# Fused read-modify-write for the last two expert units: residual rows gathered early, final accumulation folded with the gate, and plain scatter in place of accumulate scatter

A Trainium2 kernel in raw Bass, reviewed for correctness before it was run.

## The reference

~~~python
import numpy as np
import jax
import jax.numpy as jnp
def _softmax(x, axis=-1):
    return jax.nn.softmax(x, axis=axis)
def _gelu(x):
    return jax.nn.gelu(x, approximate=True)
def _silu(x):
    return jax.nn.silu(x)
def _sigmoid(x):
    return jax.nn.sigmoid(x)
def _layernorm(x, axis=-1, eps=1e-05):
    m = jnp.mean(x, axis=axis, keepdims=True)
    v = jnp.var(x, axis=axis, keepdims=True)
    return (x - m) / jnp.sqrt(v + eps)
def _scatter_add(tgt, idx, src, axis=0):
    return tgt.at[idx].add(src)
def _segment_sum(src, seg, n):
    return jax.ops.segment_sum(src, seg, n)
kernel_name = 'mk_adaln_d1_jaxref_r4_3e8f2e'
def setup_inputs(seed: int=0):
    np.random.seed(seed)
    _w = jnp.asarray
    def _L0_attn_setup():
        import jax, jax.numpy as jnp
        import numpy as np
        from jax import lax
        def _causal_depthwise_conv(x, conv_w, conv_b):
            K = conv_w.shape[-1]
            xc = jnp.transpose(x, (0, 2, 1))
            xc = jnp.pad(xc, ((0, 0), (0, 0), (K - 1, 0)))
            D = xc.shape[1]
            y = lax.conv_general_dilated(xc, conv_w, window_strides=(1,), padding='VALID', dimension_numbers=('NCH', 'OIH', 'NCH'), feature_group_count=D)
            y = y + conv_b[None, :, None]
            return jnp.transpose(y, (0, 2, 1))
        key = jax.random.key(seed)
        ks = jax.random.split(key, 7)
        B, L, Dm, S, K = (4, 1024, 512, 128, 4)
        s = 0.02
        x = jax.random.normal(ks[0], (B, L, Dm), dtype=jnp.float32)
        Wxproj = jax.random.normal(ks[1], (2 * S + 1, Dm), dtype=jnp.float32) * s
        Winproj = jax.random.normal(ks[2], (S, Dm), dtype=jnp.float32) * s
        Woutproj = jax.random.normal(ks[3], (Dm, S), dtype=jnp.float32) * s
        conv_w = jax.random.normal(ks[4], (Dm, 1, K), dtype=jnp.float32) * 0.5
        conv_b = jax.random.normal(ks[5], (Dm,), dtype=jnp.float32) * 0.02
        A_log = jnp.log(jnp.arange(1, S + 1, dtype=jnp.float32))
        D = jnp.ones((Dm,), dtype=jnp.float32)
        return {'x': x, 'Wxproj': Wxproj, 'Winproj': Winproj, 'Woutproj': Woutproj, 'conv_w': conv_w, 'conv_b': conv_b, 'A_log': A_log, 'D': D}
    _L0_attn_in = _L0_attn_setup()
    def _L0_ffn_setup():
        import jax, jax.numpy as jnp
        import numpy as np
        DIM = 512
        HIDDEN = 2048
        NUM_EXPERTS = 2
        BATCH, SEQ = (4, 256)
        key = jax.random.key(seed)
        k1, k2, k3, k4 = jax.random.split(key, 4)
        x = jax.random.normal(k1, (BATCH, SEQ, DIM), dtype=jnp.float32)
        w_router = jax.random.normal(k2, (NUM_EXPERTS, DIM), dtype=jnp.float32) * (1.0 / np.sqrt(DIM))
        w_fc = jax.random.normal(k3, (NUM_EXPERTS, HIDDEN, DIM), dtype=jnp.float32) * (1.0 / np.sqrt(DIM))
        w_proj = jax.random.normal(k4, (NUM_EXPERTS, DIM, HIDDEN), dtype=jnp.float32) * (1.0 / np.sqrt(HIDDEN))
        return {'x': x, 'w_router': w_router, 'w_fc': w_fc, 'w_proj': w_proj}
    _L0_ffn_in = _L0_ffn_setup()
    _L0_c = _w((lambda *s: np.random.randn(*s).astype(np.float32) * 0.05)(4, 512))
    _L0_wmod = _w((lambda *s: np.random.randn(*s).astype(np.float32) * 0.05)(512, 6 * 512) * 512 ** (-0.5))
    _d = {'L0_attn_x': _L0_attn_in['x'], 'L0_attn_Wxproj': _L0_attn_in['Wxproj'], 'L0_attn_Winproj': _L0_attn_in['Winproj'], 'L0_attn_Woutproj': _L0_attn_in['Woutproj'], 'L0_attn_conv_w': _L0_attn_in['conv_w'], 'L0_attn_conv_b': _L0_attn_in['conv_b'], 'L0_attn_A_log': _L0_attn_in['A_log'], 'L0_attn_D': _L0_attn_in['D'], 'L0_ffn_w_router': _L0_ffn_in['w_router'], 'L0_ffn_w_fc': _L0_ffn_in['w_fc'], 'L0_ffn_w_proj': _L0_ffn_in['w_proj'], 'L0_c': _L0_c, 'L0_wmod': _L0_wmod}
    _x0 = _d['L0_attn_x']
    _d['L0_attn_x'] = jax.random.normal(jax.random.fold_in(jax.random.key(seed), 1), (4, 512, 512), dtype=_x0.dtype)
    del _x0
    return _d
def reference(L0_attn_x, L0_attn_Wxproj, L0_attn_Winproj, L0_attn_Woutproj, L0_attn_conv_w, L0_attn_conv_b, L0_attn_A_log, L0_attn_D, L0_ffn_w_router, L0_ffn_w_fc, L0_ffn_w_proj, L0_c, L0_wmod):
    def _L0_attn_ref(x, Wxproj, Winproj, Woutproj, conv_w, conv_b, A_log, D):
        import jax, jax.numpy as jnp
        import numpy as np
        from jax import lax
        def _causal_depthwise_conv(x, conv_w, conv_b):
            K = conv_w.shape[-1]
            xc = jnp.transpose(x, (0, 2, 1))
            xc = jnp.pad(xc, ((0, 0), (0, 0), (K - 1, 0)))
            D = xc.shape[1]
            y = lax.conv_general_dilated(xc, conv_w, window_strides=(1,), padding='VALID', dimension_numbers=('NCH', 'OIH', 'NCH'), feature_group_count=D)
            y = y + conv_b[None, :, None]
            return jnp.transpose(y, (0, 2, 1))
        S = A_log.shape[0]
        x_conv = _causal_depthwise_conv(x, conv_w, conv_b)
        ssm_params = jnp.einsum('bld,pd->blp', x, Wxproj)
        Bmat = ssm_params[..., :S]
        Cmat = ssm_params[..., S:2 * S]
        delta = jax.nn.softplus(ssm_params[..., 2 * S:])
        A = -jnp.exp(A_log)
        deltaA = jnp.exp(A[None, None, :] * delta)
        x_state = jnp.einsum('bld,sd->bls', x_conv, Winproj)
        Bu = delta * Bmat * x_state
        def combine(c1, c2):
            a1, b1 = c1
            a2, b2 = c2
            return (a1 * a2, a2 * b1 + b2)
        _, h = lax.associative_scan(combine, (deltaA, Bu), axis=1)
        h_mod = Cmat * h
        out = jnp.einsum('bls,ds->bld', h_mod, Woutproj) + D[None, None, :] * x_conv
        return out
    def _L0_ffn_ref(x, w_router, w_fc, w_proj):
        import jax, jax.numpy as jnp
        import numpy as np
        DIM = 512
        HIDDEN = 2048
        NUM_EXPERTS = 2
        BATCH, SEQ = (4, 256)
        bsz, seq, dim = x.shape
        num_experts = w_router.shape[0]
        x_flat = x.reshape(-1, dim)
        logits = x_flat @ w_router.T
        probs = jax.nn.softmax(logits, axis=-1)
        top_idx = jnp.argmax(probs, axis=-1)
        top_weight = jnp.take_along_axis(probs, top_idx[:, None], axis=1)[:, 0]
        h = jnp.einsum('nd,ehd->enh', x_flat, w_fc)
        a = jnp.square(jnp.where(h >= 0, h, 0.5 * h))
        expert_out = jnp.einsum('enh,edh->end', a, w_proj)
        mask = (top_idx[None, :] == jnp.arange(num_experts)[:, None]).astype(x.dtype)
        out = jnp.einsum('end,en->nd', expert_out, mask * top_weight[None, :])
        return out.reshape(bsz, seq, dim)
    x = L0_attn_x
    mod = (_silu(L0_c) @ L0_wmod).reshape(L0_c.shape[0], 6, 1, -1)
    sa, ca, ga, sb, cb, gb = (mod[:, 0], mod[:, 1], mod[:, 2], mod[:, 3], mod[:, 4], mod[:, 5])
    ga = (2 * (ga >= 0) - 1) * jnp.maximum(jnp.abs(ga), 0.25)
    gb = (2 * (gb >= 0) - 1) * jnp.maximum(jnp.abs(gb), 0.25)
    h = _layernorm(x, axis=-1) * (1 + ca) + sa
    x = x + ga * _L0_attn_ref(h, L0_attn_Wxproj, L0_attn_Winproj, L0_attn_Woutproj, L0_attn_conv_w, L0_attn_conv_b, L0_attn_A_log, L0_attn_D)
    h = _layernorm(x, axis=-1) * (1 + cb) + sb
    x = x + gb * _L0_ffn_ref(h, L0_ffn_w_router, L0_ffn_w_fc, L0_ffn_w_proj)
    return x
_drawn_inputs = setup_inputs
def setup_inputs(seed=0):
    import zlib
    import numpy as np
    out = dict(_drawn_inputs(seed))
    spreads = {'L0_attn_D': (1.0, 0.6)}
    factors = {'L0_attn_Wxproj': 8.0,
     'L0_attn_Winproj': 8.0,
     'L0_attn_Woutproj': 7.459,
     'L0_attn_conv_b': 8.0,
     'L0_attn_A_log': 8.0,
     'L0_ffn_w_router': 8.0,
     'L0_ffn_w_fc': 8.0,
     'L0_ffn_w_proj': 8.0}
    for name, (base, spread) in spreads.items():
        noise = np.random.default_rng([zlib.crc32(name.encode()), seed]).standard_normal(out[name].shape)
        drawn = base * np.exp(spread * noise) if base else spread * noise
        out[name] = jnp.asarray(drawn.astype(out[name].dtype))
    for name, factor in factors.items():
        out[name] = (out[name] * factor).astype(out[name].dtype)
    return out
~~~

## The kernel before

This version passed the check below.

Parts that the change does not touch are left out, as marked.

~~~python
import concourse.bass as bass
from concourse import mybir
import numpy as np
from contextlib import ExitStack
F32 = mybir.dt.float32
F32R = mybir.dt.float32r
I32 = mybir.dt.int32
U32 = mybir.dt.uint32
ALU = mybir.AluOpType
ACT = mybir.ActivationFunctionType
P = 128
NB = 4
L = 512
DM = 512
S = 128
TAPS = 4
PAD = TAPS - 1
HID = 2048
NE = 2
TOK = NB * L
KT = DM // P
TJ = L // P
UNITS = (4, 4, 4, 3, 2)
NU = len(UNITS)
FIRST = (0, 4, 8, 12, 15)
NSUB = sum(UNITS)
WIDE = max(UNITS)
ROWS = NSUB * P
HB = 256
NHB = HID // HB
HM = HB // P
CH = 8
META = 4
XRING = 3
EPS = 1e-5
NO_TOKEN = 2 * TOK - 1
class Steps:
    def __init__(self, eng, sem):
        self.eng, self.sem, self.n = eng, sem, 0
    def mark(self, ins):
        ins.then_inc(self.sem, 1)
        self.n += 1
        return self.n
    def settle(self):
        self.eng.wait_ge(self.sem, self.n)
# ... lines 46 to 48 left out
def wait(eng, sem, count):
    if isinstance(count, int) and count <= 0:
        return
    eng.wait_ge(sem, count)
def build(nc, x, cT, wmod, wx, win, wout, conv_w, conv_b, A_log, Dvec, w_router, wffn, out):
    with ExitStack() as ctx:
        base = (nc.sbuf_base + 63) // 64 * 64
        def at(name, shape, dt, offset):
            return nc.alloc_sbuf_tensor_at(name, shape, dt, offset=base + offset)
        def sem(name):
            return ctx.enter_context(nc.semaphore(name))
        def psum(name):
            return ctx.enter_context(nc.psum_tensor(name, [P, 512], F32))
        CHB = CH * 512 * 4
        o_raw, o_whi = 0, CHB
        o_wlo = o_whi + 2 * CHB
        o_xs = o_wlo + 2 * CHB
        XSB = KT * ROWS * 4
        o_acc = o_xs + 2 * XSB
        AB = HM * WIDE * P * 4
        o_a = o_acc + NSUB * DM * 4
        o_const = o_a + 3 * AB
        raw = at("raw", [P, CH, 512], F32, o_raw)
        Whi = at("Whi", [P, 2, CH, 512], F32R, o_whi)
        Wlo = at("Wlo", [P, 2, CH, 512], F32R, o_wlo)
        XSfull = at("XSfull", [P, KT, ROWS], F32, o_xs)
        XSlo = at("XSlo", [P, KT, ROWS], F32R, o_xs)
        XShi = at("XShi", [P, KT, ROWS], F32R, o_xs + XSB)
        acc = at("acc", [P, NSUB, DM], F32, o_acc)
        ahi = at("ahi", [P, HM, WIDE * P], F32R, o_a)
        a_full = at("a_full", [P, HM, WIDE * P], F32, o_a + AB)
        alo = at("alo", [P, HM, WIDE * P], F32R, o_a + AB)
        twice_h = at("twice_h", [P, HM, WIDE * P], F32, o_a + 2 * AB)
        EARLY = CHB // (DM * 4)
        gb_row = [at(f"gb_row{n}", [P, DM], F32, (o_raw if n < 2 * EARLY else o_wlo - 2 * CHB) + n * DM * 4) for n in range(NSUB)]
        ZB = TJ * DM * 4
        res = at("res", [P, 2, TJ, DM], F32, o_whi + CHB)
        z = [at(f"z{b}", [P, TJ, DM], F32, o) for b, o in enumerate((o_wlo + CHB, o_wlo + CHB + ZB, o_raw, o_raw + ZB))]
        bc = at("bc", [P, NB, DM], F32, o_wlo + CHB)
        z2 = at("z2", [P, TJ, DM], F32, o_wlo + CHB + ZB)
        cur = [o_xs + XSB]
        limit = [o_const]
        def take(name, shape, dt=F32):
            o = cur[0]
            cur[0] += (int(np.prod(shape[1:])) * 4 + 31) // 32 * 32
            assert cur[0] <= limit[0], (name, cur[0] - limit[0])
            return at(name, shape, dt, o)
        x_in = take("x_in", [P, XRING, TJ, DM])
        eabs = take("eabs", [P, L])
        Bu = junk = eabs
        w1 = take("w1", [P, L])
        dA = w1
        lw = take("lw", [P, L])
        delta = lw
        hs = take("hs", [P, L])
        hT = [take("hT0", [P, KT, L + PAD]), at("hT1", [P, KT, L + PAD], F32, o_wlo)]
        xc = take("xc", [P, 2, KT, L])
        diag = take("diag", [P, 2, KT, P])
        wx_sb = take("wx_sb", [P, KT, 2 * S + 1])
        win_sb = take("win_sb", [P, KT, S])
        woutg = [take(f"woutg{b}", [P, DM]) for b in range(NB)]
        perm = take("perm", [P, TJ, P])
        rowT = take("rowT", [KT * NB, 3, P])
        ga_bc = at("ga_bc", [P, NB, DM], F32, o_xs)
        wm = [at(f"wm{n}", [P, KT, 512], F32, o) for n, o in enumerate((o_raw, o_raw + ZB, o_whi, o_whi + ZB, o_xs + ZB, o_xs + 2 * ZB))]
        cur[0], limit[0] = o_const, 229368 - base
        const = take
        wout_sb = const("wout_sb", [P, DM])
        ident = const("ident", [P, P])
        before = const("before", [P, P])
# ... lines 119 to 165 left out
        place_col = const("place_col", [P, TJ])
        run = const("run", [P, 1])
        posI = const("posI", [P, 2, TJ], I32)
        offI = const("offI", [P, 2, TJ], I32)
        tokbat = const("tokbat", [P, NB * TJ, 2], I32)
        tokF = const("tokF", [P, NB * TJ])
        back = const("back", [P, NB * TJ])
        blkF = const("blkF", [P, NB * TJ])
        pback = const("pback", [P, 1])
        n0f = const("n0f", [P, 1])
        n0I = const("n0I", [P, 1], I32)
        gapI = const("gapI", [P, 1], I32)
        begun = const("begun", [P, NB * TJ])
        over = const("over", [P, 3])
        total = const("total", [P, 2])
        rest = const("rest", [P, 2])
        front = const("front", [P, NU + 1])
        width = const("width", [P, NU])
        reach = const("reach", [P, NU])
        behind = const("behind", [P, NU])
        taken = const("taken", [P, NU])
        ends = const("ends", [P, NU])
        startf = const("startf", [P, NU])
        startI = const("startI", [P, NU], I32)
        pickI = const("pickI", [P, NU + 1], I32)
        meta = const("meta", [P, 2, TJ, META])
        sorted_meta = const("sorted_meta", [P, NSUB, META])
        bank = [psum(f"bank{i}") for i in range(8)]
        pT = bank[0:2]
        pB, pC, pD, pX = bank[2:6]
        pO = bank[6:8]
        hP = (bank[0:2], bank[2:4])
        yP = bank[4:8]
        ga_dram = nc.dram_tensor("ga_rows", [NB, DM], F32, kind="Internal").ap()
        gb_dram = nc.dram_tensor("gb_rows", [NB, DM], F32, kind="Internal").ap()
        wd_dram = nc.dram_tensor("router_rows", [NB, DM], F32, kind="Internal").ap()
        meta_dram = nc.dram_tensor("sorted_rows", [ROWS, META], F32, kind="Internal").ap()
        s_c = sem("c_landed")
        s_wm = [sem(f"wmod_landed{i}") for i in range(6)]
        s_small = sem("small_landed")
        s_wt = sem("mixer_weights_landed")
        s_wr = sem("router_landed")
        s_gbc = sem("ga_broadcast_landed")
        s_bc = sem("router_rows_landed")
        s_md = sem("mod_stored")
        s_x = [sem(f"x_landed{b}") for b in range(NB)]
        s_raw = [sem("raw_fc_landed"), sem("raw_proj_landed")]
        s_mt = sem("sorted_meta_landed")
        s_x2o = [sem(f"residuals_stored{b}") for b in range(NB)]
        s_sc2 = [sem(f"meta_scattered{i}") for i in range(2)]
        SC2_TOTAL = (16 * (NB // 2 * TJ + 1), 16 * NB // 2 * TJ)
        s_gr = [sem(f"gb_row_landed{n}") for n in range(NSUB)]
        s_out = sem("out_scattered")
        s_pass = sem("waits_passed")
        s_const = sem("pool_consts")
        s_dconst = sem("dve_consts")
        s_sil = sem("silu_exp_done")
        s_silu = sem("silu_ready")
        s_cols = sem("mod_columns_ready")
        s_mm = sem("mod_row_done")
        s_wdb = sem("delta_weights_ready")
        s_Dga = sem("D_ga_ready")
        s_diag = sem("diagonals_ready")
        s_wg = sem("out_weights_ready")
        s_ga = sem("ga_ready")
        s_gb = sem("gb_ready")
        s_wd = sem("router_columns_ready")
        s_sm = sem("router_sums_done")
        s_scal = sem("router_sums_ready")
        s_tr = sem("columns_turned")
        s_row = sem("turned_rows_ready")
        s_A = sem("A_exp_done")
        s_An = sem("A_ready")
        s_zz = sem("mixer_stats_ready")
        s_l0 = sem("mixer_ln_step")
        s_r0 = sem("mixer_rstd_guess")
        s_rs = sem("mixer_rstd_ready")
        s_z = sem("z_ready")
        s_zT = sem("zT_done")
        s_hT = sem("hT_ready")
# ... lines 246 to 295 left out
        s_au = sem("a_used_first_half")
        s_yy = sem("y_done")
        s_yu = sem("y_used")
        s_or = sem("out_row_ready")
        NBLK = NB * TJ
        FROM_BACK = ROWS - P
        out_bank = (pO[0], pO[1], pX, pB)
        ORDER = (1, 2, 3, 0)
# ... lines 304 to 308 left out
        def _(sp):
# ... lines 310 to 363 left out
            sp.wait_ge(s_unit, 2)
            start_row = [sp.value_load(startI[0:1, u:u + 1], min_val=0, max_val=ROWS - P * UNITS[u]) for u in range(NU)]
            for i in range(2):
                sp.wait_ge(s_sc2[i], SC2_TOTAL[i])
            for u in range(NU):
                sp.dma_start(sorted_meta[:, FIRST[u]:FIRST[u] + UNITS[u], :],
                             meta_dram[bass.ds(start_row[u], P * UNITS[u]), :].rearrange("(s p) c -> p s c", p=P)).then_inc(s_mt, 16)
            with sp.Fori(2, NHB) as hb:
                for i in range(2):
                    sp.wait_ge(s_whi, CH * (hb - 1) + 4 * i + 4)
# ... lines 374 to 376 left out
        def _(pool):
# ... lines 378 to 381 left out
            pool.memset(gap[:, :], 0.0).then_inc(s_const, 1)
            pool.iota(colidx[:, :].bitcast(I32), pattern=[[1, P]], base=0, channel_multiplier=0).then_inc(s_const, 1)
            pool.wait_ge(s_const, 6)
            pool.affine_select(out=ident[:, :], in_=ident[:, :], compare_op=ALU.not_equal, fill=1.0, base=0,
                               pattern=[[-1, P]], channel_multiplier=1).then_inc(s_const, 1)
            pool.affine_select(out=before[:, :], in_=before[:, :], compare_op=ALU.is_gt, fill=0.0, base=0,
                               pattern=[[1, P]], channel_multiplier=-1).then_inc(s_const, 1)
            pool.iota(gap[:, 1:2].bitcast(I32), pattern=[[0, 1]], base=NO_TOKEN,
                      channel_multiplier=0).then_inc(s_const, 1)
            pool.memset(meta[:, :, :, :], 0.0).then_inc(s_pad, 1)
            for u in range(NU):
                left = NSUB - FIRST[u] - UNITS[u]
                pool.memset(width[:, u:u + 1], float(UNITS[u])).then_inc(s_vec, 1)
                pool.memset(reach[:, u:u + 1], float(UNITS[u] + left)).then_inc(s_vec, 1)
                pool.memset(behind[:, u:u + 1], float(P * left)).then_inc(s_vec, 1)
            pool.wait_ge(s_const, 9)
            pool.wait_ge(s_pad, 1)
            def low(hb, c):
                pool.wait_ge(s_whi, CH * hb + c + 1)
                pool.tensor_tensor(Wlo[:, hb % 2, c, :], raw[:, c, :], Whi[:, hb % 2, c, :].bitcast(F32),
                                   ALU.subtract).then_inc(s_wlo, 1)
            for b in range(NB):
                wait(pool, s_sc2[b % 2], 16 * TJ * (b // 2))
                pool.tensor_copy(meta[:, b % 2, :, 1:3].bitcast(I32), tokbat[:, TJ * b:TJ * b + TJ, :]).then_inc(s_tid, 1)
                pool.wait_ge(s_pos, b + 1)
                pool.wait_ge(s_tw, b + 1)
                pool.wait_ge(s_tid, b + 1)
                for j in range(TJ):
                    pool.indirect_dma_start(out=meta_dram, out_offset=bass.IndirectOffsetOnAxis(ap=posI[:, b % 2, j:j + 1], axis=0),
                                            in_=meta[:, b % 2, j, :], in_offset=None).then_inc(s_sc2[b % 2], 16)
            pool.wait_ge(s_n0, 1)
            pool.indirect_dma_start(out=meta_dram, out_offset=bass.IndirectOffsetOnAxis(ap=gapI[:, 0:1], axis=0),
                                    in_=gap[:, :], in_offset=None).then_inc(s_sc2[0], 16)
            with pool.Fori(1, NHB) as hb:
                with pool.Fori(0, CH) as c:
                    low(hb, c)
            def gather_gb(n):
                pool.indirect_dma_start(out=gb_row[n][:, :], out_offset=None, in_=gb_dram,
                                        in_offset=bass.IndirectOffsetOnAxis(
                                            ap=sorted_meta[:, n, 2:3].bitcast(I32), axis=0)).then_inc(s_gr[n], 16)
            pool.wait_ge(s_md, 192)
            pool.wait_ge(s_mt, 16 * NU)
            pool.wait_ge(s_whi, CH * NHB)
            pool.wait_ge(s_wlo, CH * NHB)
            for b in range(NB):
                pool.wait_ge(s_x2o[b], 16)
            def gather_on(unit, rows):
                pool.wait_ge(s_h[0], unit + 1)
                for n in rows:
                    gather_gb(n)
            def add_rows(u):
                for n in range(FIRST[u], FIRST[u] + UNITS[u]):
                    pool.wait_ge(s_or, n + 1)
                    pool.indirect_dma_start(out=out, out_offset=bass.IndirectOffsetOnAxis(ap=sorted_meta[:, n, 1:2].bitcast(I32), axis=0),
                                            in_=acc[:, n, :], in_offset=None, bounds_check=TOK - 1, oob_is_err=False,
                                            compute_op=ALU.add).then_inc(s_out, 16)
            last = NU * (NHB - 1)
            gather_on(last - 2, range(0, 4))
            gather_on(last - 1, range(4, EARLY))
            pool.wait_ge(s_yy, NSUB * (NHB - 1))
            gather_on(last, range(EARLY, EARLY + 3))
            gather_on(last + 1, range(EARLY + 3, EARLY + 6))
            add_rows(0)
            gather_on(last + 2, range(EARLY + 6, NSUB))
            for u in range(1, NU):
                add_rows(u)
            pool.wait_ge(s_out, 16 * NSUB)
        @block.scalar
        def _(act):
            def guess1(b):
                act.wait_ge(s_zz, b + 1)
                act.activation(lnv[:, :], ve[:, :], ACT.Ln).then_inc(s_l0, 1)
                act.wait_ge(s_l0, b + 1)
                act.activation(r0[:, :], lnv[:, :], ACT.Exp, scale=-0.5).then_inc(s_r0, 1)
            def normalize1(b):
                act.wait_ge(s_rs, b + 1)
                if b >= 2:
                    act.wait_ge(s_mm, b - 1)
                for j in range(TJ):
                    act.activation(z[b][:, j, :], x_in[:, b % XRING, j, :], ACT.Identity, bias=nm[:, j:j + 1],
                                   scale=rs[:, j:j + 1]).then_inc(s_z, 1)
            def modulate1(b):
                wait(act, s_cv, KT * (b - 1))
                wait(act, s_pb, 2 * (b - 1))
                for k in range(KT):
                    act.wait_ge(s_zT, KT * b + k + 1)
                    act.activation(hT[b % 2][:, k, PAD:PAD + L], pT[k % 2][:, :], ACT.Identity,
                                   bias=cols[:, 0, k, b:b + 1], scale=cols[:, 1, k, b:b + 1]).then_inc(s_hT, 1)
            def last_tap(b):
                wait(act, s_y, TJ * (b - 1))
                for k in range(KT):
                    act.wait_ge(s_hT, KT * b + k + 1)
                    act.activation(xc[:, b % 2, k, :], hT[b % 2][:, k, PAD:PAD + L], ACT.Identity,
                                   bias=cb[:, k:k + 1], scale=cw[:, k, PAD:TAPS]).then_inc(s_y0, 1)
# ... lines 476 to 510 left out
            def place(b):
# ... lines 512 to 517 left out
                for j in range(TJ):
# ... lines 519 to 523 left out
                    for k in range(KT):
                        act.activation(XSfull[:, k, bass.ds(first[j], P)], place_bank[b][j][:, P * k:P * k + P], ACT.Identity,
                                       bias=cols[:, 4, k, b:b + 1], scale=cols[:, 3, k, b:b + 1]).then_inc(s_e0, 1)
                    if b < NB - 1:
                        act.wait_ge(s_e0, KT * (n + 1))
                        act.activation(XSfull[:, :, bass.ds(first[j] + (FROM_BACK - P * n), P)],
                                       XSfull[:, :, bass.ds(first[j], P)], ACT.Copy).then_inc(s_e1, 1)
            act.preload_act_table_set("natural_log_exp_and_others")
            act.wait_ge(s_c, 16)
# ... lines 533 to 580 left out
            act.wait_ge(s_unit, 2)
            start_row = [act.value_load(startI[0:1, u:u + 1], min_val=0, max_val=ROWS - P * UNITS[u]) for u in range(NU)]
            def high_rows(u):
                for k in range(KT):
                    act.activation(XShi[:, k, bass.ds(start_row[u], P * UNITS[u])], XSfull[:, k, bass.ds(start_row[u], P * UNITS[u])],
                                   ACT.Copy).then_inc(s_xhi, 1)
            def job(par, hb, u, between=()):
                i, w = NU * hb + u, P * UNITS[u]
                for m in range(HM):
                    act.wait_ge(s_h[m], i + 1)
# ... lines 591 to 594 left out
                for m in range(HM):
                    act.wait_ge(s_q2[m], i + 1)
                    if m < HM - 1:
                        wait(act, s_au, i)
                    else:
                        wait(act, s_yy, NSUB * hb + FIRST[u])
                    act.activation(ahi[:, m, 0:w], twice_h[:, m, 0:w], ACT.Square, scale=0.5).then_inc(s_ah[m], 1)
                    act.activation(a_full[:, m, 0:w], twice_h[:, m, 0:w], ACT.Square, scale=0.5).then_inc(s_af[m], 1)
# ... lines 603 to 608 left out
            for u in range(NU):
                job(0, 0, u, (u + 2,) if u + 2 < NU else ())
                if u == 1:
                    for b in range(NB):
# ... lines 613 to 615 left out
            def block_of_units(par, hb):
                job(par, hb, 0)
                act.wait_ge(s_yy, NSUB * hb)
                for u in range(1, NU):
                    job(par, hb, u)
                    if u in (1, 2):
                        split_half(par, hb + 1, u - 1)
            for hb in range(1, NHB - 1):
                block_of_units(hb % 2, hb)
            for u in range(NU):
                job(1, NHB - 1, u)
        @block.tensor
        def _(pe):
            def mod_columns(r):
                pe.wait_ge(s_wm[r], 16)
                if r in (2, 3):
                    pe.wait_ge(s_cols, r if r == 3 else 1)
                for m in range(KT):
                    for k in range(KT):
# ... lines 635 to 682 left out
            def skip_product(b, j):
# ... lines 684 to 696 left out
                for m in range(KT):
                    pe.matmul(out_bank[j][:, P * m:P * m + P], xc[:, b % 2, m, P * j:P * j + P], diag[:, b % 2, m, :],
                              start=(m == 0), stop=False)
            def state_output(b, j):
                pe.matmul(out_bank[j][:, :], hs[:, P * j:P * j + P], woutg[b][:, :], start=False, stop=True).then_inc(s_y, 1)
            def prefix(b):
                pe.wait_ge(s_m1, b + 1)
# ... lines 704 to 777 left out
            PARTS = ((0, 0), (0, 1), (1, 0))
            W, XS, A = (Whi, Wlo), (XShi, XSlo), (ahi, alo)
            def fc(par, hb, u, landing=False):
                i, w = NU * hb + u, P * UNITS[u]
                def body(pieces):
# ... lines 783 to 808 left out
            def proj(par, hb, u):
                i = NU * hb + u
                def body(experts):
                    for m in range(HM):
                        for s in range(UNITS[u]):
# ... lines 814 to 816 left out
                            if m == HM - 1:
                                mm.then_inc(s_yy, 1)
                        if m < HM - 1:
                            mm.then_inc(s_au, 1)
                wait(pe, s_yu, NSUB * hb + FIRST[u])
                for m in range(HM):
                    pe.wait_ge(s_al2[m], i + 1)
# ... lines 824 to 836 left out
            def proj_weights_ready(hb):
                pe.wait_ge(s_whi, CH * (hb + 1))
                pe.wait_ge(s_wlo, CH * (hb + 1))
            def rest_of_block(par, hb, last=False):
                fc(par, hb, 1)
                proj_weights_ready(hb)
# ... lines 843 to 870 left out
        def _(dve):
            own = Steps(dve, s_dve)
            def stats(rows, stt, mvt, vet, done):
                if rows is not None:
                    for j in range(TJ):
# ... lines 876 to 880 left out
                own.settle()
                dve.tensor_scalar(vet[:, :], mvt[:, :, 1], EPS, None, ALU.add).then_inc(done, 1)
            def newton(vet, guess, tmp, rst, mvt, nmt, ready):
                own.link(dve.tensor_tensor(tmp[:, :], guess[:, :], guess[:, :], ALU.mult))
# ... lines 885 to 909 left out
            def softplus_residue(b):
                dve.wait_ge(s_u, b + 1)
                dve.tensor_scalar(w1[:, :], eabs[:, :], 1.0, None, ALU.add).then_inc(s_w1, 1)
                dve.wait_ge(s_w1, 2 * b + 1)
                own.link(dve.scalar_tensor_tensor(eabs[:, :], w1[:, :], -1.0, eabs[:, :], ALU.add, ALU.subtract))
# ... lines 915 to 943 left out
            def stats2(b):
                stats(None, st2, mv2, ve2, s_ve2)
            def newton2(b):
                dve.wait_ge(s_r2, b + 1)
# ... lines 948 to 958 left out
            def margins(b):
# ... lines 960 to 965 left out
                wait(dve, s_pf, 2 * b)
                dve.tensor_scalar(m1[:, :], lg[:, :], 0.0, None, ALU.is_gt).then_inc(s_m1, 1)
                dve.scalar_tensor_tensor(al[:, :], lg[:, :], -1.0, lg[:, :], ALU.mult, ALU.max).then_inc(s_al, 1)
            def candidates(b):
# ... lines 970 to 984 left out
            def permutations(b):
                wait(dve, s_pz, TJ * b)
                for j in range(TJ):
                    dve.tensor_scalar(perm[:, j, :], colidx[:, :], place_col[:, j:j + 1], None, ALU.is_equal).then_inc(s_pm, 1)
            def positions(b):
                wait(dve, s_sc2[b % 2], 16 * TJ * (b // 2))
                dve.tensor_tensor(posI[:, b % 2, :], pos[:, :], rank[:, :], ALU.subtract).then_inc(s_pos, 1)
            def top_weight(b):
                dve.wait_ge(s_ea, b + 1)
                own.link(dve.tensor_scalar(den[:, :], eal[:, :], 1.0, None, ALU.add))
                dve.wait_ge(s_pad, 1)
                dve.reciprocal(meta[:, b % 2, :, 0:1], den[:, :].rearrange("p (j o) -> p j o", o=1)).then_inc(s_tw, 1)
            def mod_columns(r, n, one):
                o = KT * NB * (r + 1)
                dve.wait_ge(s_mm, r + 1)
                return dve.tensor_scalar(cols[:, n, :, :].rearrange("p k b -> p (k b)"), mod_bank[r][:, o:o + KT * NB], one, None, ALU.add)
            def assign_units():
                dve.wait_ge(s_vec, 3 * NU)
                own.link(dve.tensor_scalar(n0f[:, :], run[:, :], -1.0, float(TOK), ALU.mult, ALU.add))
                own.link(dve.tensor_scalar(begun[:, :], blkF[:, :], n0f[:, 0:1], None, ALU.is_lt))
                level = begun[:, :].rearrange("p (a f) -> p a f", f=4)
                own.mark(dve.tensor_reduce(total[:, 0:1], begun[:, :], mybir.AxisListType.X, ALU.add))
# ... lines 1007 to 1009 left out
                own.link(dve.scalar_tensor_tensor(rest[:, 0:1], total[:, 1:2], -4.0, total[:, 0:1], ALU.mult, ALU.add))
                own.link(dve.tensor_scalar(front[:, 3:4], rest[:, 0:1], 3.0, None, ALU.is_ge))
                own.link(dve.scalar_tensor_tensor(rest[:, 1:2], front[:, 3:4], -3.0, rest[:, 0:1], ALU.mult, ALU.add))
                own.mark(dve.tensor_scalar(front[:, 4:5], rest[:, 1:2], 1.0, None, ALU.is_ge))
                own.link(dve.tensor_scalar(front[:, 5:6], rest[:, 1:2], 2.0, None, ALU.is_ge))
                dve.tensor_scalar(pickI[:, :], front[:, :], -2.0, 2.0, ALU.mult, ALU.add).then_inc(s_unit, 1)
                own.mark(dve.tensor_tensor(startf[:, :], front[:, 0:NU], reach[:, :], ALU.mult))
# ... lines 1017 to 1022 left out
            def clamp(n, signal):
                g = cols[:, n, :, :].rearrange("p k b -> p (k b)")
                own.mark(dve.tensor_scalar(sign[:, :], g, 0.0, 2.0, ALU.is_ge, ALU.mult))
                own.link(dve.scalar_tensor_tensor(size[:, :], g, -1.0, g, ALU.mult, ALU.max))
                own.link(dve.tensor_scalar(size[:, :], size[:, :], 0.25, None, ALU.max))
                dve.scalar_tensor_tensor(g, sign[:, :], -1.0, size[:, :], ALU.add, ALU.mult).then_inc(signal, 1)
            def turned_rows(n):
# ... lines 1030 to 1032 left out
            def router_columns(n, src):
                for k in range(KT):
                    dve.tensor_scalar(wdcol[:, n, k, :], cols[:, src, k, :], wdiff[:, k:k + 1], None, ALU.mult).then_inc(s_wd, 1)
            def out_weights(b):
                dve.wait_ge(s_gbc, 16 * NB)
# ... lines 1038 to 1046 left out
            dve.wait_ge(s_sil, 1)
            own.link(dve.tensor_scalar(sct[:, :], sc[:, :], 1.0, None, ALU.add))
            own.link(dve.reciprocal(sct[:, :], sct[:, :]))
            dve.tensor_tensor(sc[:, :], c_sb[:, :], sct[:, :], ALU.mult).then_inc(s_silu, 1)
            dve.wait_ge(s_const, 9)
            own.mark(dve.tensor_copy(tokF[:, :], tokbat[:, :, 0]))
            own.link(dve.tensor_copy(colidx[:, :], colidx[:, :].bitcast(I32)))
            own.mark(dve.tensor_scalar(back[:, :], tokF[:, :], -1.0, float(ROWS - 1), ALU.mult, ALU.add))
            own.mark(dve.tensor_scalar(pback[:, :], tokF[:, 0:1], -1.0, float(P - 1), ALU.mult, ALU.add))
            own.link(dve.tensor_scalar(blkF[:, :], tokF[:, :], tokF[:, 0:1], None, ALU.subtract))
            stats1(0)
            newton1(0)
            mod_columns(0, 1, 1.0).then_inc(s_cols, 1)
            mod_columns(1, 0, 0.0).then_inc(s_cols, 1)
            dve.wait_ge(s_A, 1)
            dve.tensor_scalar(Acol[:, :], Acol[:, :], -1.0, None, ALU.mult).then_inc(s_An, 1)
            dve.wait_ge(s_wt, 48)
            for k in range(KT):
                ins = dve.tensor_scalar(wdb[:, k, :], ones[:, :], wx_sb[:, k, 2 * S:2 * S + 1], None, ALU.mult)
                if k < KT - 1:
                    own.mark(ins)
                else:
                    ins.then_inc(s_wdb, 1)
            dve.wait_ge(s_wr, 16)
# ... lines 1071 to 1076 left out
            for k in range(KT):
                dve.tensor_scalar(Dga[:, k, :], cols[:, 2, k, :], Dv[:, k:k + 1], None, ALU.mult).then_inc(s_Dga, 1)
            taps = {}
            conv(0, 0, range(KT), taps)
# ... lines 1081 to 1092 left out
            for b in range(NB):
# ... lines 1094 to 1101 left out
                if nxt:
# ... lines 1103 to 1105 left out
                    between = [lambda: conv(b + 1, 1, (2,), taps), lambda: conv(b + 1, 1, (3,), taps),
                               lambda: conv(b + 1, 2, (0,), taps), lambda: conv(b + 1, 2, (1,), taps)]
                else:
                    lows(range(4))
                for n in range(TJ):
                    residual(b, n)
                    if nxt:
                        between[n]()
                    else:
                        row_stats2(b, n)
                if nxt:
# ... lines 1117 to 1150 left out
            for j in range(TJ):
# ... lines 1152 to 1154 left out
                for k in range(KT):
                    dve.tensor_scalar(XSfull[:, k, bass.ds(first[j] + (FROM_BACK - P * n), P)], place_bank[b][j][:, P * k:P * k + P],
                                      cols[:, 3, k, b:b + 1], cols[:, 4, k, b:b + 1], ALU.mult, ALU.add).then_inc(s_e1d, 1)
            dve.tensor_scalar(gapI[:, :], tokF[:, 0:1], n0f[:, 0:1], None, ALU.add).then_inc(s_n0, 1)
            positions(b)
            top_weight(b)
            start_row = [dve.value_load(startI[0:1, u:u + 1], min_val=0, max_val=ROWS - P * UNITS[u]) for u in range(NU)]
            def low_rows(u):
                for k in range(KT):
                    dve.wait_ge(s_xhi, KT * u + k + 1)
                    dve.tensor_tensor(XSlo[:, k, bass.ds(start_row[u], P * UNITS[u])], XSfull[:, k, bass.ds(start_row[u], P * UNITS[u])],
                                      XShi[:, k, bass.ds(start_row[u], P * UNITS[u])].bitcast(F32), ALU.subtract).then_inc(s_xlo, 1)
            def twice(par, hb, u):
                i, w = NU * hb + u, P * UNITS[u]
                for m in range(HM):
                    dve.wait_ge(s_relu[m], i + 1)
                    dve.tensor_tensor(twice_h[:, m, 0:w], twice_h[:, m, 0:w], hP[(par + u) % 2][m][:, 0:w], ALU.add).then_inc(s_q2[m], 1)
            def low(hb, u):
                i, w = NU * hb + u, P * UNITS[u]
                for m in range(HM):
                    dve.wait_ge(s_af[m], i + 1)
                    dve.tensor_tensor(alo[:, m, 0:w], a_full[:, m, 0:w], ahi[:, m, 0:w].bitcast(F32),
                                      ALU.subtract).then_inc(s_al2[m], 1)
            def accumulate(mode, hb, u):
                for s in range(UNITS[u]):
                    n = FIRST[u] + s
                    dve.wait_ge(s_yy, NSUB * hb + n + 1)
                    if mode == "first":
                        dve.tensor_copy(acc[:, n, :], yP[s][:, :]).then_inc(s_yu, 1)
                    else:
                        dve.tensor_tensor(acc[:, n, :], acc[:, n, :], yP[s][:, :], ALU.add).then_inc(s_yu, 1)
            def finish_rows(u):
                if u == 0:
                    dve.wait_ge(s_mt, 16 * NU)
                for n in range(FIRST[u], FIRST[u] + UNITS[u]):
                    dve.wait_ge(s_yu, NSUB * (NHB - 1) + n + 1)
                    dve.wait_ge(s_gr[n], 16)
                    dve.scalar_tensor_tensor(acc[:, n, :], acc[:, n, :], sorted_meta[:, n, 0:1], gb_row[n][:, :], ALU.mult,
                                             ALU.mult).then_inc(s_or, 1)
            low_rows(0)
            low_rows(1)
            lows(range(4, CH))
            for u in range(NU):
                twice(0, 0, u)
                if u + 2 < NU:
                    low_rows(u + 2)
                if u > 0:
                    accumulate("first", 0, u - 1)
                low(0, u)
            def block_of_units(par, hb, mode="add"):
                twice(par, hb, 0)
                accumulate(mode, hb - 1, NU - 1)
                low(hb, 0)
                for u in range(1, NU):
                    twice(par, hb, u)
                    accumulate("add", hb, u - 1)
                    low(hb, u)
            block_of_units(1, 1, "first")
            for hb in range(2, NHB - 1):
                block_of_units(hb % 2, hb)
            twice(1, NHB - 1, 0)
            accumulate("add", NHB - 2, NU - 1)
            low(NHB - 1, 0)
            for u in range(1, NU):
                twice(1, NHB - 1, u)
                accumulate("add", NHB - 1, u - 1)
                low(NHB - 1, u)
                finish_rows(u - 1)
            accumulate("add", NHB - 1, NU - 1)
            finish_rows(NU - 1)
def kernel(**inputs):
    import concourse.bacc as bacc
    from concourse.bass_utils import run_bass_kernel_spmd as run_spmd
    a = {k.removeprefix("L0_"): np.asarray(v) for k, v in inputs.items()}
    def rows(m):
        return m.reshape(m.shape[0] // P, P, -1).transpose(1, 0, 2)
    fc = a["ffn_w_fc"].reshape(NE, NHB, HB, KT, P).transpose(1, 4, 0, 3, 2).reshape(NHB, P, CH // 2, 512)
    proj = a["ffn_w_proj"].reshape(NE, DM, NHB, HM, P).transpose(2, 4, 0, 3, 1).reshape(NHB, P, CH // 2, 512)
    arrays = {
        "x": a["attn_x"].reshape(NB, TJ, P, DM).transpose(0, 2, 1, 3),
        "cT": rows(a["c"].T).reshape(P, KT * NB),
        "wmod": a["wmod"].reshape(KT, P, 6, DM).transpose(2, 1, 0, 3),
        "wx": rows(a["attn_Wxproj"].T),
        "win": rows(a["attn_Winproj"].T),
        "wout": a["attn_Woutproj"].T,
        "conv_w": rows(a["attn_conv_w"].reshape(DM, TAPS)),
        "conv_b": a["attn_conv_b"].reshape(KT, P).T,
        "A_log": a["attn_A_log"].reshape(S, 1),
        "Dvec": a["attn_D"].reshape(KT, P).T,
        "w_router": rows(a["ffn_w_router"].T),
        "wffn": np.concatenate([fc, proj], axis=2),
    }
    arrays = {k: np.ascontiguousarray(v) for k, v in arrays.items()}
    nc = bacc.Bacc("TRN2", target_bir_lowering=False, num_devices=1)
    args = [nc.dram_tensor(k, v.shape, mybir.dt.from_np(v.dtype), kind="ExternalInput").ap() for k, v in arrays.items()]
    out = nc.dram_tensor("out", (TOK, DM), F32, kind="ExternalOutput").ap()
    build(nc, *args, out)
    r = run_spmd(nc, [arrays], core_ids=[0])
    return r.results[0]["out"].reshape(NB, L, DM)
~~~

## The change

The change shortens the tail of the expert phase. For the last two units (rows 12 to 16) the residual rows of `out` are gathered into SBUF ahead of time. The partial sum over the first seven hidden blocks is gated and added to them while the tensor engine still works. The last block's product then needs only one gated multiply straight from PSUM and one add, after which the finished rows are written with a plain scatter instead of an accumulating one. Gate rows are re-ordered in the freed weight buffers so that rows 15 and 16 arrive early.

~~~diff
--- before.py
+++ after.py
@@ -78,10 +78,13 @@
         ahi = at("ahi", [P, HM, WIDE * P], F32R, o_a)
         a_full = at("a_full", [P, HM, WIDE * P], F32, o_a + AB)
         alo = at("alo", [P, HM, WIDE * P], F32R, o_a + AB)
         twice_h = at("twice_h", [P, HM, WIDE * P], F32, o_a + 2 * AB)
-        EARLY = CHB // (DM * 4)
-        gb_row = [at(f"gb_row{n}", [P, DM], F32, (o_raw if n < 2 * EARLY else o_wlo - 2 * CHB) + n * DM * 4) for n in range(NSUB)]
+        OWN = FIRST[NU - 2]
+        def old_weights(name, i):
+            return at(name, [P, DM], F32, (o_raw if i < 2 * CHB // (DM * 4) else o_wlo - 2 * CHB) + i * DM * 4)
+        GATES = (0, 1, 2, 3, NSUB - 2, NSUB - 1, 4, 5, 6, 7, 8, 9, 10, 11, 12, 13, 14)
+        gb_row = [old_weights(f"gb_row{n}", GATES.index(n)) for n in range(NSUB)]
         ZB = TJ * DM * 4
         res = at("res", [P, 2, TJ, DM], F32, o_whi + CHB)
         z = [at(f"z{b}", [P, TJ, DM], F32, o) for b, o in enumerate((o_wlo + CHB, o_wlo + CHB + ZB, o_raw, o_raw + ZB))]
         bc = at("bc", [P, NB, DM], F32, o_wlo + CHB)
@@ -189,8 +192,10 @@
         startI = const("startI", [P, NU], I32)
         pickI = const("pickI", [P, NU + 1], I32)
         meta = const("meta", [P, 2, TJ, META])
         sorted_meta = const("sorted_meta", [P, NSUB, META])
+        own_row = [old_weights(f"own_row{n}", NSUB + n) for n in range(UNITS[NU - 2])] + \
+                  [const(f"own_row{n}", [P, DM]) for n in range(UNITS[NU - 2], NSUB - OWN)]
         bank = [psum(f"bank{i}") for i in range(8)]
         pT = bank[0:2]
         pB, pC, pD, pX = bank[2:6]
         pO = bank[6:8]
@@ -214,8 +219,11 @@
         s_x2o = [sem(f"residuals_stored{b}") for b in range(NB)]
         s_sc2 = [sem(f"meta_scattered{i}") for i in range(2)]
         SC2_TOTAL = (16 * (NB // 2 * TJ + 1), 16 * NB // 2 * TJ)
         s_gr = [sem(f"gb_row_landed{n}") for n in range(NSUB)]
+        s_own = [sem(f"own_row_landed{n}") for n in range(NSUB - OWN)]
+        s_pre = [sem(f"own_row_{what}") for what in ("scaled", "added")]
+        s_tail = sem("own_row_finished")
         s_out = sem("out_scattered")
         s_pass = sem("waits_passed")
         s_const = sem("pool_consts")
         s_dconst = sem("dve_consts")
@@ -424,28 +432,49 @@
             pool.wait_ge(s_whi, CH * NHB)
             pool.wait_ge(s_wlo, CH * NHB)
             for b in range(NB):
                 pool.wait_ge(s_x2o[b], 16)
-            def gather_on(unit, rows):
+            def gather_own(n):
+                pool.indirect_dma_start(out=own_row[n - OWN][:, :], out_offset=None, in_=out,
+                                        in_offset=bass.IndirectOffsetOnAxis(ap=sorted_meta[:, n, 1:2].bitcast(I32), axis=0),
+                                        bounds_check=TOK - 1, oob_is_err=False).then_inc(s_own[n - OWN], 16)
+            def unit_begun(unit):
                 pool.wait_ge(s_h[0], unit + 1)
-                for n in rows:
-                    gather_gb(n)
             def add_rows(u):
                 for n in range(FIRST[u], FIRST[u] + UNITS[u]):
                     pool.wait_ge(s_or, n + 1)
                     pool.indirect_dma_start(out=out, out_offset=bass.IndirectOffsetOnAxis(ap=sorted_meta[:, n, 1:2].bitcast(I32), axis=0),
                                             in_=acc[:, n, :], in_offset=None, bounds_check=TOK - 1, oob_is_err=False,
                                             compute_op=ALU.add).then_inc(s_out, 16)
+            def put_rows(u):
+                for n in range(FIRST[u], FIRST[u] + UNITS[u]):
+                    pool.wait_ge(s_or, n + 1)
+                    pool.indirect_dma_start(out=out, out_offset=bass.IndirectOffsetOnAxis(ap=sorted_meta[:, n, 1:2].bitcast(I32), axis=0),
+                                            in_=acc[:, n, :], in_offset=None, bounds_check=TOK - 1,
+                                            oob_is_err=False).then_inc(s_out, 16)
             last = NU * (NHB - 1)
-            gather_on(last - 2, range(0, 4))
-            gather_on(last - 1, range(4, EARLY))
+            unit_begun(last - 2)
+            for n in range(4):
+                gather_gb(n)
+            for n in range(NSUB - 2, NSUB):
+                gather_own(n)
+            unit_begun(last - 1)
+            for n in (NSUB - 2, NSUB - 1, 4, 5):
+                gather_gb(n)
             pool.wait_ge(s_yy, NSUB * (NHB - 1))
-            gather_on(last, range(EARLY, EARLY + 3))
-            gather_on(last + 1, range(EARLY + 3, EARLY + 6))
-            add_rows(0)
-            gather_on(last + 2, range(EARLY + 6, NSUB))
-            for u in range(1, NU):
+            unit_begun(last)
+            for n in range(6, OWN):
+                gather_gb(n)
+            unit_begun(last + 1)
+            for n in range(OWN, NSUB - 2):
+                gather_gb(n)
+                gather_own(n)
+            for n in range(NSUB - OWN):
+                pool.wait_ge(s_own[n], 16)
+            for u in range(NU - 2):
                 add_rows(u)
+            for u in range(NU - 2, NU):
+                put_rows(u)
             pool.wait_ge(s_out, 16 * NSUB)
         @block.scalar
         def _(act):
             def guess1(b):
@@ -1182,16 +1211,38 @@
                     if mode == "first":
                         dve.tensor_copy(acc[:, n, :], yP[s][:, :]).then_inc(s_yu, 1)
                     else:
                         dve.tensor_tensor(acc[:, n, :], acc[:, n, :], yP[s][:, :], ALU.add).then_inc(s_yu, 1)
-            def finish_rows(u):
+            def finish_rows(u, rows=slice(None)):
                 if u == 0:
                     dve.wait_ge(s_mt, 16 * NU)
-                for n in range(FIRST[u], FIRST[u] + UNITS[u]):
+                for n in range(FIRST[u], FIRST[u] + UNITS[u])[rows]:
                     dve.wait_ge(s_yu, NSUB * (NHB - 1) + n + 1)
                     dve.wait_ge(s_gr[n], 16)
                     dve.scalar_tensor_tensor(acc[:, n, :], acc[:, n, :], sorted_meta[:, n, 0:1], gb_row[n][:, :], ALU.mult,
                                              ALU.mult).then_inc(s_or, 1)
+            prepared = {n: i + 1 for i, n in enumerate((NSUB - 2, NSUB - 1, *range(OWN, NSUB - 2)))}
+            def prepare_rows(rows):
+                for n in rows:
+                    if prepared[n] == 1:
+                        dve.wait_ge(s_mt, 16 * NU)
+                    dve.wait_ge(s_yu, NSUB * (NHB - 2) + n + 1)
+                    dve.wait_ge(s_gr[n], 16)
+                    dve.scalar_tensor_tensor(acc[:, n, :], acc[:, n, :], sorted_meta[:, n, 0:1], gb_row[n][:, :], ALU.mult,
+                                             ALU.mult).then_inc(s_pre[0], 1)
+                for n in rows:
+                    dve.wait_ge(s_pre[0], prepared[n])
+                    dve.wait_ge(s_own[n - OWN], 16)
+                    dve.tensor_tensor(acc[:, n, :], acc[:, n, :], own_row[n - OWN][:, :], ALU.add).then_inc(s_pre[1], 1)
+            def last_rows(u):
+                rows = range(FIRST[u], FIRST[u] + UNITS[u])
+                for n in rows:
+                    dve.wait_ge(s_yy, NSUB * (NHB - 1) + n + 1)
+                    dve.wait_ge(s_pre[1], prepared[n])
+                    dve.scalar_tensor_tensor(gb_row[n][:, :], yP[n - FIRST[u]][:, :], sorted_meta[:, n, 0:1], gb_row[n][:, :],
+                                             ALU.mult, ALU.mult).then_inc(s_tail, 1)
+                    dve.wait_ge(s_tail, n - OWN + 1)
+                    dve.tensor_tensor(acc[:, n, :], acc[:, n, :], gb_row[n][:, :], ALU.add).then_inc(s_or, 1)
             low_rows(0)
             low_rows(1)
             lows(range(4, CH))
             for u in range(NU):
@@ -1214,15 +1265,20 @@
                 block_of_units(hb % 2, hb)
             twice(1, NHB - 1, 0)
             accumulate("add", NHB - 2, NU - 1)
             low(NHB - 1, 0)
-            for u in range(1, NU):
+            early = ((), (NSUB - 2, NSUB - 1), (OWN, OWN + 1), (OWN + 2,))
+            for u in range(1, NU - 1):
                 twice(1, NHB - 1, u)
+                prepare_rows(early[u])
                 accumulate("add", NHB - 1, u - 1)
                 low(NHB - 1, u)
-                finish_rows(u - 1)
-            accumulate("add", NHB - 1, NU - 1)
-            finish_rows(NU - 1)
+                finish_rows(u - 1, slice(2) if u == NU - 2 else slice(None))
+            twice(1, NHB - 1, NU - 1)
+            finish_rows(NU - 3, slice(2, None))
+            low(NHB - 1, NU - 1)
+            last_rows(NU - 2)
+            last_rows(NU - 1)
 def kernel(**inputs):
     import concourse.bacc as bacc
     from concourse.bass_utils import run_bass_kernel_spmd as run_spmd
     a = {k.removeprefix("L0_"): np.asarray(v) for k, v in inputs.items()}
~~~

## The check

The check is the build for the chip, then a run in the instruction-level simulator with its race detector on. The run must end, and the outputs must be finite and agree with the reference within bounds. The ways it can end:

A. it passes
B. a data race: two accesses to the same memory (SBUF, PSUM or DRAM) that nothing orders, a PSUM bank conflict among them
C. a semaphore race: a wait that different increments can meet, or an increment or clear that is not ordered with a wait and can change what the wait sees
D. deadlock or hang: instructions wait on each other for ever, whether the build finds the cycle, the simulator stops, or the run times out
E. NaN or inf turns up in an output or on the way
F. wrong values: finite, but they differ from the reference by more than the check allows
G. a read of memory that was never written or still holds another tile's data, or an access out of bounds
H. the build refuses the kernel: no space, an operand or instruction that the hardware rules do not allow, or a check of the builder such as low-precision accumulation
I. the chip stops the program with an error

## The review, before the run

**Count of `s_yu` (least trust).** Only `accumulate` increments `s_yu`, once per row.
- Blocks 0 to 6 still give 7 × 17 = 119.
- In block 7 the new loop is `for u in range(1, NU - 1)`, so `accumulate("add", NHB - 1, u - 1)` runs for units 0, 1 and 2 only. That adds 4 + 4 + 4 = 12, for a total of 131.
- The removed `accumulate` calls covered units 3 and 4. `last_rows` replaces them but signals only `s_tail` and `s_or`.

The tensor engine is not in the diff. Its `proj` still begins with `wait(pe, s_yu, NSUB * hb + FIRST[u])`.
- For hb = 7, u = 3 this asks for 119 + 12 = 131, which is met.
- For hb = 7, u = 4 it asks for 119 + 15 = 134, and nothing supplies the last three.

That wait guards reuse of `yP[0]` and `yP[1]`, which unit 3 has just filled. The vector engine does read them in `last_rows(NU - 2)`, but the reading instruction increments only `s_tail`. PE therefore stops before `proj(1, 7, 4)`. DVE then stops in `last_rows(NU - 1)` at `s_yy >= 135`, and Pool stops in `put_rows(4)` at `s_or >= 16`. The loop closes with no way out. The elided PE lines could only escape this by not calling `proj` for the last unit.

**Unwritten partitions of `own_row` (second suspicion).** Gap rows carry `NO_TOKEN` = 4095. `gather_own` has `bounds_check=TOK - 1, oob_is_err=False`, so those partitions are presumably skipped.
- The 128 gap rows start at row n0, around the expert boundary. The unit layout appears to leave unit 4 in the middle, so rows 15 and 16 normally hold some of them.
- Their `own_row` tiles are fresh `const` space with no memset, so the simulator has NaN there.
- `prepare_rows` adds it into `acc` at u = 1, before the PE stall. The NaN stays in its own partitions, and the bounds check in `put_rows` drops those rows, so no output is touched.
- A simulator that objects to NaN in an intermediate would stop here first.

`own_row` 0 to 2 lie over old `Wlo` data and are finite.

**Buffer reuse, safe.**
- Gate slots 0 to 7 (rows 0–3, 15, 16, 4, 5) lie in `raw`, behind `s_whi >= 64` and `s_wlo >= 64`.
- Slots 8 to 15 lie in `Whi[0]`. Slot 16 and `own_row` 0 to 2 (slots 17–19) lie in `Wlo[0]`. All are gathered after `s_yy >= 119`, when block 6's matmuls are finished.
- `GATES` is a permutation of 0 to 16, so no slot is shared.

**DRAM `out`.** `gather_own` follows the `s_x2o` waits. Pool waits for all five `s_own` before any accumulate or put. Each real token sits in one sorted row, so add and put touch different rows.

**Other counts, safe.**
- `prepared` maps 15, 16, 12, 13, 14 to 1 through 5, in the order of the `early` calls.
- `s_tail` runs 1 to 5 by row.
- `s_or` stays in row order: 0–3, 4–7, 8–9, 10–11, 12–14, 15–16.
- `prepare_rows` asks for at most `s_yu` = 119, already reached.
- Gathers of rows 12 to 14 need `s_h[0] >= 37`, which is reached before DVE waits on them.

**Operands and numerics.** The tail `scalar_tensor_tensor` has one PSUM tensor input and one SBUF tensor input. This keeps to the Trainium skill's PSUM page, which allows a VectorE instruction one PSUM tensor input. The algebra, residual + w·g·(sum of blocks 0–6) + w·g·y7, matches the old result up to rounding.

**Space.** `const` grows by 4096 bytes, guarded by the assert in `take`. The elided tiles prevent a full sum.

Chances: A 3%, B 3%, C 1%, D 55%, E 23%, F 1%, G 8%, H 5%, I 1%.
Forecast: D

## The result

The version produced NaN or inf.

~~~text
NonfiniteError: own_row3_188 has 57856 nan elements, 88.28125%
~~~

## The repair

A later version passed the same check. Against the failing version:

~~~diff
--- before.py
+++ after.py
@@ -216,19 +216,19 @@
         s_x = [sem(f"x_landed{b}") for b in range(NB)]
         s_raw = [sem("raw_fc_landed"), sem("raw_proj_landed")]
         s_mt = sem("sorted_meta_landed")
         s_x2o = [sem(f"residuals_stored{b}") for b in range(NB)]
         s_sc2 = [sem(f"meta_scattered{i}") for i in range(2)]
         SC2_TOTAL = (16 * (NB // 2 * TJ + 1), 16 * NB // 2 * TJ)
         s_gr = [sem(f"gb_row_landed{n}") for n in range(NSUB)]
         s_own = [sem(f"own_row_landed{n}") for n in range(NSUB - OWN)]
         s_pre = [sem(f"own_row_{what}") for what in ("scaled", "added")]
-        s_tail = sem("own_row_finished")
+        s_clear = sem("own_rows_cleared")
         s_out = sem("out_scattered")
         s_pass = sem("waits_passed")
         s_const = sem("pool_consts")
         s_dconst = sem("dve_consts")
         s_sil = sem("silu_exp_done")
         s_silu = sem("silu_ready")
         s_cols = sem("mod_columns_ready")
         s_mm = sem("mod_row_done")
         s_wdb = sem("delta_weights_ready")
@@ -391,18 +391,20 @@
             pool.iota(colidx[:, :].bitcast(I32), pattern=[[1, P]], base=0, channel_multiplier=0).then_inc(s_const, 1)
             pool.wait_ge(s_const, 6)
             pool.affine_select(out=ident[:, :], in_=ident[:, :], compare_op=ALU.not_equal, fill=1.0, base=0,
                                pattern=[[-1, P]], channel_multiplier=1).then_inc(s_const, 1)
             pool.affine_select(out=before[:, :], in_=before[:, :], compare_op=ALU.is_gt, fill=0.0, base=0,
                                pattern=[[1, P]], channel_multiplier=-1).then_inc(s_const, 1)
             pool.iota(gap[:, 1:2].bitcast(I32), pattern=[[0, 1]], base=NO_TOKEN,
                       channel_multiplier=0).then_inc(s_const, 1)
             pool.memset(meta[:, :, :, :], 0.0).then_inc(s_pad, 1)
+            for n in range(UNITS[NU - 2], NSUB - OWN):
+                pool.memset(own_row[n][:, :], 0.0).then_inc(s_clear, 1)
             for u in range(NU):
                 left = NSUB - FIRST[u] - UNITS[u]
                 pool.memset(width[:, u:u + 1], float(UNITS[u])).then_inc(s_vec, 1)
                 pool.memset(reach[:, u:u + 1], float(UNITS[u] + left)).then_inc(s_vec, 1)
                 pool.memset(behind[:, u:u + 1], float(P * left)).then_inc(s_vec, 1)
             pool.wait_ge(s_const, 9)
             pool.wait_ge(s_pad, 1)
             def low(hb, c):
                 pool.wait_ge(s_whi, CH * hb + c + 1)
@@ -449,18 +451,19 @@
                 for n in range(FIRST[u], FIRST[u] + UNITS[u]):
                     pool.wait_ge(s_or, n + 1)
                     pool.indirect_dma_start(out=out, out_offset=bass.IndirectOffsetOnAxis(ap=sorted_meta[:, n, 1:2].bitcast(I32), axis=0),
                                             in_=acc[:, n, :], in_offset=None, bounds_check=TOK - 1,
                                             oob_is_err=False).then_inc(s_out, 16)
             last = NU * (NHB - 1)
             unit_begun(last - 2)
             for n in range(4):
                 gather_gb(n)
+            pool.wait_ge(s_clear, NSUB - OWN - UNITS[NU - 2])
             for n in range(NSUB - 2, NSUB):
                 gather_own(n)
             unit_begun(last - 1)
             for n in (NSUB - 2, NSUB - 1, 4, 5):
                 gather_gb(n)
             pool.wait_ge(s_yy, NSUB * (NHB - 1))
             unit_begun(last)
             for n in range(6, OWN):
                 gather_gb(n)
@@ -1233,20 +1236,20 @@
                     dve.wait_ge(s_pre[0], prepared[n])
                     dve.wait_ge(s_own[n - OWN], 16)
                     dve.tensor_tensor(acc[:, n, :], acc[:, n, :], own_row[n - OWN][:, :], ALU.add).then_inc(s_pre[1], 1)
             def last_rows(u):
                 rows = range(FIRST[u], FIRST[u] + UNITS[u])
                 for n in rows:
                     dve.wait_ge(s_yy, NSUB * (NHB - 1) + n + 1)
                     dve.wait_ge(s_pre[1], prepared[n])
                     dve.scalar_tensor_tensor(gb_row[n][:, :], yP[n - FIRST[u]][:, :], sorted_meta[:, n, 0:1], gb_row[n][:, :],
-                                             ALU.mult, ALU.mult).then_inc(s_tail, 1)
-                    dve.wait_ge(s_tail, n - OWN + 1)
+                                             ALU.mult, ALU.mult).then_inc(s_yu, 1)
+                    dve.wait_ge(s_yu, NSUB * (NHB - 1) + n + 1)
                     dve.tensor_tensor(acc[:, n, :], acc[:, n, :], gb_row[n][:, :], ALU.add).then_inc(s_or, 1)
             low_rows(0)
             low_rows(1)
             lows(range(4, CH))
             for u in range(NU):
                 twice(0, 0, u)
                 if u + 2 < NU:
                     low_rows(u + 2)
                 if u > 0:
~~~

## Which parts matter

Each of these was run through the same check:

- only the part of the repair at lines 1242 to 1243 (from `ALU.mult, ALU.mult).then_inc(s_tail, 1)`) of the failing version: produced NaN or inf, as before
- the repair without its part at lines 400 to 400 (from `for u in range(NU):`) of the failing version: deadlocked ("DeadlockException: Deadlock detected! / simulate(): machine quiescent with 6 timeline(s) still parked — deadlock: /   core 0 I-10128: parked on SemWait { wait: SyncWait { sync_type: semaphore, id: 237, ant_name: Some("y_used"), wait_mode: sem_ge_imm, wait_value: Some(123), wait_reg: None }, receive_overhead_ns: 12 }")
- the repair without its part at lines 458 to 458 (from `for n in range(NSUB - 2, NSUB):`) of the failing version: passed the check

## Why

The message gives 57856 NaN elements in `own_row3`. The tile has 128 × 512 elements, and 57856 / 512 = 113, so 113 whole partitions were never written and 15 were.

`OWN = FIRST[NU - 2]` is 12, so `own_row[3]` belongs to row 15. `own_row[3]` and `own_row[4]` are the two tiles made with `const(f"own_row{n}", [P, DM])`, which is fresh space that no printed line fills. The only writer is `gather_own`, with `bounds_check=TOK - 1, oob_is_err=False`.

Gap rows of the sorted table carry `NO_TOKEN` = 2 × 2048 − 1 = 4095, which is above 2047. The gather skips those partitions without an error, and the simulator's fill for unwritten memory stays there. Row 15 therefore held 15 tokens. That fits the 128-row gap covering 113 partitions of this row.

The reader is `prepare_rows((15, 16))`, called in trip u = 1 of the last block. After `s_own[3]` reaches 16 it adds the whole tile: `dve.tensor_tensor(acc[:, n, :], acc[:, n, :], own_row[n - OWN][:, :], ALU.add)`. The semaphore says that the gather has completed, not that every partition was filled. The message names the tensor and not the instruction, so that this add raised it is an inference.

`own_row` 0 to 2 occupy slots 17 to 19, over the old `Wlo[0]`, which holds finite data. The repair does not clear them, and it passes.

The cure is `pool.memset(own_row[n][:, :], 0.0)` for n = 3 and 4. It gives the skipped partitions defined bytes. Their sums never reach `out`, because `put_rows` drops the same indices, so the memset changes no result.

The repair's other effective part is in `last_rows`, where the gated multiply now increments `s_yu` in place of `s_tail`. Applied alone, it still gave NaN, so it does not touch the reported fault. It mends a second one.
- In the failing version `s_yu` can reach at most 119 + 12 = 131.
- `proj` for the last unit of the last block waits for `NSUB * hb + FIRST[u]` = 119 + 15 = 134.
- `last_rows(NU - 1)` itself needs that unit's `s_yy`, so the wait cannot be avoided.

That stall would come after the NaN. PE needs DVE's `low` of units 1 to 3 to get there, and by the inference above DVE stops in `prepare_rows` at u = 1, before the first of them. A run with the memset and the old `s_tail` is not shown, so the second fault rests on the printed counts.

The wait on `s_clear` is not needed for this check: the repair without it passed. Another chain orders memset and gather: Pool waits for `s_tid`, raised by its own later `tensor_copy`, before it issues `gather_own`.

The run without the memset deadlocked for a reason of its own. Pool's `wait_ge(s_clear, 2)` then has no increment, and it stands before `gather_gb(15)`. DVE, in trip u = 1, waits for `s_gr[15]` inside `prepare_rows`, which precedes `accumulate("add", NHB - 1, 0)`. That call would raise `s_yu` to 123. The parked wait for 123 fits PE's `proj` of unit 1 (119 + 4). This run shows a wait left without its signal, and not the 134 stall.

The smallest set shown to pass is the memset, with the semaphore `s_clear` that it increments, plus the `s_yu` change.

## On a chip

The unwritten bytes would do no harm to the result by the code: the Trainium skill's VectorE page describes the 128 partition lanes as independent, and `put_rows` drops the gap indices by its bounds check, so only the checker objects to them. The second fault would hang a chip, since `s_yu` stops at 131 and PE waits for 134. That rests on the printed code, not on a run.

## The review in hindsight

The review named the cause and chose another letter. It wrote that the tiles are "fresh `const` space with no memset, so the simulator has NaN there", and that `prepare_rows` adds it "at u = 1, before the PE stall". With that order stated, the earlier event decides how the version fails first.

The step that went wrong is "A simulator that objects to NaN in an intermediate would stop here first". It was left as a condition and weighed at 23% against 55% for the later stall. The letter E covers NaN "on the way", so the harmlessness of the partitions for `out`, which the review argued correctly, was no reason to rank E second.

The amount was also knowable in kind: 128 gap rows carry index 4095, and the review itself placed some of them in rows 15 and 16.

The `s_yu` count of 131 against 134 agrees with the repair, which adds five increments, the first three of which meet the wait for 134. No run isolates it.

## What to carry to other kernels

A gather with a bounds check and `oob_is_err=False` completes its semaphore even when it leaves partitions unwritten. If its destination is fresh memory and a full-tile operation reads it, clear the tile first and order the clear before the gather, even when the bad rows are dropped later. When two faults are found, work out from the waits between the engines which is reached first, and weigh that one first. When a new path replaces a helper that signalled a semaphore, add up that semaphore's final count against every remaining wait.
